# Attention block with RMS-normalised rotary heads and a gated multi-layer feed-forward

A Trainium2 kernel in raw Bass, and a series of changes to it. Each change is traced through the code, then its result is given.

A preamble projects queries, keys and values for the first tokens on the tensor engine, squares the queries and keys and takes the inverse roots of their variances on the scalar engine, and applies the rotary tables on the vector engine, using PSUM banks 0–7 and the `prep` and `held` buffers. `direct_rows` writes the first two head groups of the first chunk into `ka` and `qa`; the rows for later groups and chunks go through `parts` to DRAM scratch by gpsimd DMAs and come back through loads on the sync queue. The steps of each of the four chunks compute logits in PSUM tiles, take `Exp` into `probs` and accumulate outputs in `O_BANK`, while feed-forward work for the previous chunk uses `MIX_BANK`. A flag `wide` selects a path that subtracts row maxima. Every cross-engine order comes from explicit semaphore counts.

## The inputs

The reference program's inputs, by name, type and shape:

~~~text
L0_attn_x: float32 [2, 1024, 128]
L0_attn_w_qkv: float32 [128, 384]
L0_attn_q_scale: float32 [8]
L0_attn_k_scale: float32 [8]
L0_attn_w_proj: float32 [128, 128]
L0_attn_b_proj: float32 [128]
L0_ffn_w1_w: float32 [512, 128]
L0_ffn_w1_s: float32 [512]
L0_ffn_w2_w: float32 [512, 128]
L0_ffn_w2_s: float32 [512]
L0_ffn_h1_w: float32 [512, 512]
L0_ffn_h1_s: float32 [512]
L0_ffn_h2_w: float32 [512, 512]
L0_ffn_h2_s: float32 [512]
L0_ffn_w3_w: float32 [128, 512]
L0_ffn_w3_s: float32 [128]
~~~

## The kernel

This version passes the check below. Parts that the changes do not touch are left out, as marked.

~~~python
from contextlib import ExitStack
import numpy as np
import concourse.bass as bass
from concourse import mybir
F32 = mybir.dt.float32
F32R = mybir.dt.float32r
BF16 = mybir.dt.bfloat16
I32 = mybir.dt.int32
ALU = mybir.AluOpType
ACT = mybir.ActivationFunctionType
AX = mybir.AxisListType
P = 128
BATCH, SEQ, DIM = 2, 1024, 128
HEADS, HD = 16, 8
TOK = BATCH * SEQ
HID = 512
CH = 512
NCH = TOK // CH
TILES = CH // P
HG = 4
NG = HEADS // HG
KT = SEQ // P
STEPS = NG * KT
BLOCKS = CH // 32
PARTS = 2
QROWS = PARTS * PARTS * HD
MPARTS = 3
HM = HID // P
VW = HD + 1
EPS_RMS, EPS_LN = 1e-6, 1e-5
LOGIT_BOUND = 60.0
MIX_FIRST = 19
MIX_CHUNK = 20
CHAIN_CHUNK = 29
C_S1, C_S2, C_H1, C_H2, C_W3 = 0, 4, 8, 12, 16
C_Q, C_QS, C_K, C_KS = 17, 18, 19, 20
C_QLOW, C_KLOW = 21, 22
NCOL = 23
C_S2H = NCOL
STORED = 16 * PARTS
LOADED = 16 * 3
ROWS_ONLY = 16 * 2
SHIFTED = 16 * HG
WARM = 8
KEEP_WARM = (5, 6, 2, 10, 2, 3)
WARM_STEPS = {28: 7}
UP_SLOTS = (14, 16, 18, 20, 22, 24, 27, 28)
GATE_STEPS = (8, 10, 12, 15)
GATE_SLOTS = (21, 26, 32, 32)
HIDDEN_SLOTS = ((33, 36, 40, 42), (44, 48, 51, 52))
GELU_STEPS = (20, 26)
GELU_TILES = (((0,), (1,), (2,), (3,)), ((0, 1), (2, 3)))
ACTS = HM + len(GELU_TILES[0]) + len(GELU_TILES[1])
HELD_STEPS = (2, 14, 18, 19, 20, 22, 25, 29)
SPLIT_SLOTS = ((42, 42, 42, 43), (52, 52, 54, 55))
X_SLOT, DOWN_SLOT, Y_SLOT = 12, 56, 59
PROJ_SLOT = 5
Q, K, QS, KS, V = range(5)
W_AT = {K: 0, KS: P, Q: 2 * P, QS: 3 * P, V: 4 * P}
DIRECT = {0: 2, 2: 3, 4: 4, 8: 6, 12: 7}
LATE = ((1, Q), (2, K), (2, Q), (3, K), (3, Q))
TASKS = (("v", 1), ("proj", 0), ("swap", 0), ("var", 0),
# ... lines 63 to 66 left out
TASK_SLOTS = (5, 10, 18, 22, 23, 26, 30, 31, 34, 38, 40, 42, 46, 48, 50, 54, 56, 59, 62)
V_PAIR = 7
SQUARE_PAIRS = (11, 23, 31, 43, 51)
RINV_PAIRS = (22, 30, 38, 49, 57)
# ... lines 71 to 79 left out
TILE_SWAPS = (43, 54)
TILE_OF = tiles_in_turn(TILE_SWAPS)
def gelu_count(layer, i):
    return HM + sum(len(GELU_TILES[n]) for n in range(layer)) + i + 1
def wait(eng, sem, count):
    if isinstance(count, int) and count <= 0:
        return
    eng.wait_ge(sem, count)
def build(nc, x_t, x_n, w_qkv, cols, scale_rows, bias, w_proj, w1, w2, h1, h2, w3, tables, means, eye, out):
    ctx = ExitStack()
    with ctx:
        def sb(name, shape, dt):
            return ctx.enter_context(nc.sbuf_tensor(name, shape, dt))
        def sem(name):
            return ctx.enter_context(nc.semaphore(name))
        q_scr = nc.dram_tensor("q_scr", [HEADS * QROWS, TOK], F32).ap()
        k_scr = nc.dram_tensor("k_scr", [HEADS * QROWS, TOK], F32).ap()
        m_scr = nc.dram_tensor("m_scr", [MPARTS, HEADS, TOK], BF16).ap()
# ... lines 98 to 133 left out
        NW = 2 * HID + 2 * HM * HID + HM * P
        W1, W2, H1, H2, W3 = 0, HID, 2 * HID, 2 * HID + HM * HID, 2 * HID + 2 * HM * HID
        STAGE = HM * HID
# ... lines 137 to 141 left out
        w_lo = sb("w_lo", [P, NW], F32R)
        x_hi = sb("x_hi", [P, CH], F32R)
        x_lo = sb("x_lo", [P, CH], F32R)
        g_hi = sb("g_hi", [P, HM, CH], F32R)
        g_lo = sb("g_lo", [P, HM, CH], F32R)
        h1_raw, h2_raw = ffn[:, 0:STAGE], sb("h2_raw", [P, STAGE], F32)
        w_raw = ffn[:, 0:H1 + HM * P]
        prep = probs[:].rearrange("p a h q -> p (a h q)")
        sq_k, sq_q, rinv_q, rot_q, sq_k1 = (prep[:, i * CH:(i + 1) * CH] for i in range(5))
        held = [ffn[:, STAGE + i * CH:STAGE + (i + 1) * CH] for i in range(8)]
        h_k, h_q, h_k1, rinv_k1, rot_k1, rinv_k, rot_k = held[0:7]
        late_sets = (held[5:8], held[2:5])
        MT = HG * TILES
        spread = r1[:].rearrange("p t c -> p (t c)")
        neg_max, max_res, max_parts = spread[:, 0:MT], spread[:, MT:2 * MT], spread[:, 2 * MT:5 * MT]
        max_padded = spread[:, 2 * MT:2 * MT + P]
        max_row = spread[0:MPARTS * MT, 2 * P:2 * P + P // 2].bitcast(BF16)
        part16 = spread[:, 3 * P:3 * P + MT // 2].bitcast(BF16)
        ps = ctx.enter_context(nc.psum_tensor("ps", [P, 8, CH], F32))
        O_BANK, MIX_BANK = 6, 7
# ... lines 162 to 172 left out
        in_h2 = sem("in_h2")
        in_w123 = sem("in_w123")
        consts = sem("consts")
        v_ones = sem("v_ones")
        ones_set = sem("ones_set")
        half_set = sem("half_set")
        o_rows_set = sem("o_rows_set")
        warm_set = sem("warm_set")
        qk_proj = sem("qk_proj")
        v_proj = sem("v_proj")
        sq_done = sem("sq_done")
        late_sq = sem("late_square_done")
        var_ready = sem("var_ready")
        ln_done = sem("ln_done")
        rinv_done = sem("rinv_done")
        rot_done = sem("rot_done")
# ... lines 189 to 241 left out
        R_PROJ, R_X, R_DOWN, R_Y = 0, 2, 4, 5
        G_ATTN, G_X, G_SPLIT, G_Y = 0, 2, 4, 6
        HT = TILES // 2
        HC = CH // 2
        def parts_of(t, at):
            return parts[:, t % 2].rearrange("p a (i q) -> p i a q", i=2)[:, at]
        def strips(scr, g):
            return scr.rearrange("(j r) t -> j r t", j=HG)[:, bass.ds(HD * PARTS * PARTS * g, HD * PARTS * PARTS)]
        def s_tile(u):
            return ps[:, 2 * TILE_OF[u]:2 * TILE_OF[u] + 2, :]
        @block.sync
        def _(sp):
            def load_x(t):
                sp.dma_start(xT[:, t * CH:(t + 1) * CH], x_t[:, t * CH:(t + 1) * CH]).then_inc(in_x[t], 16)
            def load_tables(n, t0, t1):
                sp.dma_start(rope_t[:, :, t0:t1], tables.rearrange("p (a t) -> p a t", a=2)[:, :, t0:t1]).then_inc(in_rope[n], 16)
            sp.dma_start(wq[:, 0:2 * P], w_qkv[:, 0:2 * P]).then_inc(in_wk, 16)
            load_tables(0, 0, HC)
            sp.dma_start(wq[:, 2 * P:4 * P], w_qkv[:, 2 * P:4 * P]).then_inc(in_wq, 16)
            load_tables(1, HC, CH)
# ... lines 262 to 270 left out
            def stored_rows(k_tiles, q_tiles):
                for t in k_tiles:
                    sp.wait_ge(k_out[t], STORED)
                for t in q_tiles:
                    sp.wait_ge(q_out[t], STORED)
            def load_rows(dst, scr, g, t0, count, signal):
                sp.dma_start(dst.bitcast(F32), strips(scr, g)[:, :, bass.ds(t0, count)]).then_inc(signal, 16)
            def load_group(c, g, shifted=False, values=True, free=True):
                slot = g % 2
                if free:
# ... lines 281 to 301 left out
            with sp.If(wide == 1):
# ... lines 303 to 307 left out
                for g in range(2):
                    load_group(0, g, shifted=True, values=False, free=False)
                sp.wait_ge(v_evac, 2)
                load_group(0, 2, shifted=True)
                load_group(0, 3, shifted=True)
# ... lines 313 to 317 left out
                sp.wait_ge(max_stored, 16 * MPARTS * NG * NCH)
                sp.wait_ge(v_evac, 4)
                with sp.Fori(1, NCH) as c:
                    for g in range(NG):
                        load_group(c, g, shifted=True)
            with sp.If(wide == 0):
                sp.wait_ge(v_evac, 2)
                stored_rows((0, 1), (0,))
                load_group(0, 2)
# ... lines 327 to 331 left out
                stored_rows((2, 3), (2, 3))
                sp.wait_ge(v_evac, 4)
                with sp.Fori(2, NCH) as c:
                    for g in range(NG):
                        load_group(c, g)
            for hf in range(2):
                sp.wait_ge(last_y, hf + 1)
                t0 = (NCH - 1) * TILES + hf * HT
                sp.dma_start(out.rearrange("(t p) c -> p t c", p=P)[:, t0:t0 + HT, :], yo[:, hf * HT:(hf + 1) * HT, :]).then_inc(last_stored, 16)
            sp.wait_ge(last_stored, 32)
        @block.gpsimd
        def _(pool):
            pool.memset(v_all[:], 1.0).then_inc(v_ones, 1)
            pool.memset(ones_k[:], 1.0).then_inc(ones_set, 1)
            pool.memset(mhalf[:], -0.5).then_inc(half_set, 1)
            pool.wait_ge(half_set, 1)
            def stage(dst, src, blocks, signal):
                pool.dma_start(dst.rearrange("p (k o) -> p k o", k=blocks), src.rearrange("(k p) o -> p k o", p=P)).then_inc(signal, 16)
            def store(n, t, at):
                rows = (k_scr, q_scr)[at][:, t * CH:(t + 1) * CH].rearrange("(r b a) t -> r b a t", b=PARTS, a=PARTS)
                for i in range(PARTS):
                    pool.wait_ge(parts_done, PARTS * n + i + 1)
                    pool.dma_start((rows[:, i, :, :], rows[:, :, i, :])[at],
                                 parts_of(t, at)[:, i:i + 1, :].bitcast(F32).to_broadcast([P, PARTS, CH])).then_inc((k_out, q_out)[at][t], 16)
            pool.wait_ge(qk_proj, 4)
            stage(h1_raw, h1, HM, in_h1)
            store(0, 0, 0)
            store(1, 0, 1)
            stage(h2_raw, h2, HM, in_h2)
            store(2, 1, 0)
            pool.wait_ge(h1_taken, 1)
            stage(w_raw[:, W1:W1 + HID], w1, 1, in_w123)
            stage(w_raw[:, W2:W2 + HID], w2, 1, in_w123)
            stage(w_raw[:, 2 * HID:2 * HID + HM * P], w3, HM, in_w123)
            store(3, 1, 1)
            store(4, 2, 0)
            store(5, 2, 1)
            store(6, 3, 0)
            store(7, 3, 1)
            def rsqrt(n):
                pool.wait_ge(var1, n + 1)
                pool.tensor_tensor(rs[:], ve[:], mhalf[:], ALU.pow).then_inc(rstd, 1)
            def finish(c):
                rsqrt(2 * c)
                rsqrt(2 * c + 1)
                pool.wait_ge(y_ready, c + 1)
                pool.dma_start(out.rearrange("(t p) c -> p t c", p=P)[:, bass.ds(c * TILES, TILES), :], yo).then_inc(stored, 16)
                pool.wait_ge(stored, 16 * (c + 1))
                pool.nop().then_inc(yo_free, 1)
            pool.nop().then_inc(yo_free, 1)
            with pool.Fori(0, NCH - 1) as c:
                finish(c)
            for n in range(4):
                tiles = slice((n % 2) * HT, (n % 2 + 1) * HT)
                pool.wait_ge(last_var, n + 1)
                pool.tensor_tensor(rs[:, tiles], ve[:, tiles], mhalf[:, tiles], ALU.pow).then_inc(last_rstd, 1)
        @block.tensor
        def _(pe):
            def proj(i, bank, t):
                return pe.matmul(bank, wq[:, W_AT[i]:W_AT[i] + P], xT[:, t * CH:(t + 1) * CH], start=True, stop=True)
            def proj_half(i, bank, hf):
                return pe.matmul(bank, wq[:, W_AT[i]:W_AT[i] + P], xT[:, hf * HC:(hf + 1) * HC], start=True, stop=True)
            def project_v(bank, t):
                for i in range(TILES):
                    mm = pe.matmul(bank[:, i * P:(i + 1) * P], xT[:, t * CH + i * P:t * CH + (i + 1) * P], wq[:, W_AT[V]:W_AT[V] + P],
                                   start=True, stop=True)
                return mm
            def variance(bank, squares):
                return pe.matmul(bank, mean8[:], squares, start=True, stop=True)
            def logits(c, step, pair, shifted):
                g, kt = divmod(step, KT)
                slot = g % 2
                if isinstance(c, int) and g < 2 and not shifted:
                    if pair == 0 and step in DIRECT:
                        pe.wait_ge(direct, DIRECT[step])
                elif kt == 0 and pair == 0:
                    if isinstance(c, int):
                        loads = ROWS_ONLY + LOADED * (g // 2) if shifted else LOADED
                    else:
                        loads = (ROWS_ONLY if shifted else 0) + LOADED * (2 * c + g // 2)
                    pe.wait_ge(aug_in[slot], loads)
                    if shifted:
                        pe.wait_ge(shift_in[slot], SHIFTED * (2 * c + g // 2 + 1))
                u = 2 * step + pair
                before = max(v for v in range(-2 * STEPS, u) if TILE_OF[v % (2 * STEPS)] == TILE_OF[u])
                if before >= 0 or not isinstance(c, int):
                    pe.wait_ge(exp_done, 64 * c + before + 1)
                for i in range(2):
                    rows = slice(32 * (2 * pair + i), 32 * (2 * pair + i) + QROWS)
                    mm = pe.matmul(s_tile(u)[:, i, :], ka[rows, slot, kt * P:(kt + 1) * P], qa[rows, slot, :], start=True, stop=not shifted)
                    if shifted:
                        m_rows = slice(rows.start, rows.start + MPARTS)
                        mm = pe.matmul(s_tile(u)[:, i, :], ones_k[m_rows, :], qm[m_rows, slot, :], start=False, stop=True)
                mm.then_inc(qk_ready, 1)
# ... lines 426 to 453 left out
            def w_at(col0):
                return w_hi[:, col0:col0 + P], w_lo[:, col0:col0 + P]
            def up(base, c, i, passes):
# ... lines 457 to 462 left out
                mm.then_inc(mix_ready, 1)
            def from_tiles(bank, c, layer, w_of, first, passes):
                for k in range(HM):
                    if first:
# ... lines 467 to 471 left out
            def hidden(base, c, layer, m, passes):
                from_tiles(mix(base), c, layer, lambda k: (H1, H2)[layer] + k * HID + m * P, m == 0, passes)
            def down(base, c, passes):
                from_tiles(mix(base), c, 2, lambda k: W3 + k * P, True, passes)
# ... lines 476 to 495 left out
            def first_task(n):
                kind, i = TASKS[n]
                bank = mix(0)
                if n == 0:
                    pe.wait_ge(rot_done, 8)
                if kind == "flag":
                    pe.wait_ge(w_split, 1)
                    mm = pe.matmul(bank[0:1, 0:1], ve[:, 0:1], ones_c[:], start=True, stop=True)
                elif kind == "v":
                    mm = project_v(bank, i)
                elif kind == "var":
                    pe.wait_ge(late_sq, i + 1)
                    mm = variance(bank, late_sets[i % 2][0])
                else:
                    t, of = LATE[i]
                    pe.wait_ge(in_x[t], 16)
                    mm = proj(of + (QS if kind == "swap" else 0), bank, t)
                mm.then_inc(mix_ready, 1)
            def first_chunk(shifted):
                use[0], given = 0, 0
                for step in range(STEPS):
                    if step == 1:
                        pe.wait_ge(rot_done, 7)
                    logits(0, step, 0, shifted)
                    logits(0, step, 1, shifted)
                    if 2 * step in TASK_SLOTS:
                        first_task(TASK_SLOTS.index(2 * step))
                    if step == 1:
                        pe.wait_ge(o_rows_set, 1)
                    if step == KT // 2 + 1:
                        pe.wait_ge(v_evac, 2)
                    if step:
                        values(0, step - 1)
                    if 2 * step + 1 in TASK_SLOTS:
                        first_task(TASK_SLOTS.index(2 * step + 1))
                assert use[0] == len(TASKS) == MIX_FIRST
            def keep_warm(count):
                for _ in range(count):
                    pe.matmul(ps[:, MIX_BANK, :], warm[:, 0:P], warm[:], start=True, stop=True)
            def chunk(c, passes, shifted):
                base = MIX_CHUNK * (c - 1) + MIX_FIRST
                use[0], given = 0, 0
                for step in range(STEPS):
                    logits(c, step, 0, shifted)
                    if passes and step in WARM_STEPS:
                        pe.wait_ge(mix_free, base + use[0])
                        keep_warm(WARM_STEPS[step])
                    logits(c, step, 1, shifted)
                    ffn_at(base, c - 1, 2 * step, passes)
                    if step and step not in HELD_STEPS:
                        for done in range(given, step):
                            values(c, done)
                        given = step
                    elif not step:
                        values(c - 1, STEPS - 1)
                    ffn_at(base, c - 1, 2 * step + 1, passes)
# ... lines 552 to 609 left out
            for _ in range(WARM):
                pe.matmul(ps[:, MIX_BANK, :], warm[:, 0:P], warm[:], start=True, stop=True)
            pe.wait_ge(in_wk, 16)
            pe.wait_ge(in_x_first, 16)
            proj_half(K, ps[:, 0, 0:HC], 0).then_inc(qk_proj, 1)
            proj_half(KS, ps[:, 1, 0:HC], 0).then_inc(qk_proj, 1)
            pe.wait_ge(in_means, 16)
            pe.wait_ge(sq_done, 1)
            variance(ps[:, 5, 0:HC], sq_k[:, 0:HC]).then_inc(var_ready, 1)
            pe.wait_ge(in_wq, 16)
            pe.wait_ge(in_x[0], 16)
            proj(Q, ps[:, 2, :], 0).then_inc(qk_proj, 1)
            proj(QS, ps[:, 3, :], 0).then_inc(qk_proj, 1)
            pe.wait_ge(sq_done, 2)
            pe.wait_ge(rot_done, 2)
            variance(ps[:, 0, :], sq_q).then_inc(var_ready, 1)
            pe.wait_ge(in_x[1], 16)
            proj(K, ps[:, MIX_BANK, :], 1).then_inc(qk_proj, 1)
            proj_half(K, ps[:, 4, 0:HC], 1).then_inc(qk_proj, 1)
            pe.wait_ge(ln_done, 1)
            proj_half(KS, ps[:, 5, 0:HC], 1).then_inc(qk_proj, 1)
            proj(KS, ps[:, O_BANK, :], 1).then_inc(qk_proj, 1)
            pe.wait_ge(in_wv, 16)
            project_v(ps[:, 1, :], 0).then_inc(v_proj, 1)
            pe.wait_ge(ln_done, 2)
            pe.wait_ge(sq_done, 3)
            variance(ps[:, 0, :], sq_k1).then_inc(var_ready, 1)
            pe.wait_ge(v_evac, 1)
            pe.wait_ge(sq_done, 4)
            variance(ps[:, 1, 0:HC], sq_k[:, HC:CH]).then_inc(var_ready, 1)
            pe.wait_ge(bound_flag, 1)
            wide = pe.value_load(flags_i[0:1, 0:1], min_val=0, max_val=1)
            pe.wait_ge(rot_done, 4)
            pe.wait_ge(ln_done, 4)
            def row_maxima(n):
                pe.wait_ge(max_in, 16 * 2 * (n + 1))
                for u in range(MT):
                    h, t = divmod(u, TILES)
                    if u >= 3:
                        pe.wait_ge(max_taken, MT * n + u - 2)
                    rows = slice(32 * h, 32 * h + QROWS)
                    for i in range(2):
                        mm = pe.matmul(s_tile(u)[:, i, :], qa[rows, 0, t * P:(t + 1) * P],
                                       ka[rows, 0, i * CH:(i + 1) * CH], start=True, stop=True)
                    mm.then_inc(max_logits, 1)
                pe.wait_ge(max_split, n + 2)
                pe.transpose(ps[:, MIX_BANK, 0:P], max_padded, ident[:]).then_inc(max_turned, 1)
            with pe.If(wide == 0):
                first_chunk(False)
# ... lines 659 to 666 left out
            with pe.Else():
                pe.wait_ge(in_res, 64)
                pe.wait_ge(rot_done, 8)
                pe.wait_ge(ln_done, 4)
                with pe.Fori(0, NG) as n:
                    row_maxima(n)
# ... lines 673 to 679 left out
                    row_maxima(n)
                pe.wait_ge(max_rows, NG * NCH)
                later_chunks(4, True)
        @block.scalar
        def _(act):
            act.dma_start(xT[:, 0:HC], x_t[:, 0:HC]).then_inc(in_x_first, 16)
            act.dma_start(col[:, 0:NCOL], cols).then_inc(in_cols, 16)
            act.dma_start(mean8[:], means).then_inc(in_means, 16)
            act.dma_start(xT[:, HC:CH], x_t[:, HC:CH]).then_inc(in_x[0], 16)
            act.dma_start(srow[:], scale_rows).then_inc(in_scales, 16)
            act.preload_act_table_set("natural_log_exp_and_others")
            act.wait_ge(consts, 1)
            def square(bank, dst):
                nc.scalar.activation(dst, bank, ACT.Square).then_inc(sq_done, 1)
            def logarithm(n, bank, dst):
                act.wait_ge(var_ready, n)
                nc.scalar.activation(dst, bank, ACT.Ln, bias=eps_c[:]).then_inc(ln_done, 1)
            def inverse_root(ln, dst):
                act.wait_ge(ln_done, ln)
                nc.scalar.activation(dst, dst, ACT.Exp, scale=-0.5).then_inc(rinv_done, 1)
            def copy_v(t, bank):
                for i in range(TILES):
                    ins = nc.scalar.copy(v_all[:, 0, :, t * TILES + i, :, 0:HD],
                                         bank[:, i * P:(i + 1) * P].rearrange("p (g h d) -> p g h d", g=NG, h=HG))
                ins.then_inc(v_evac, 1)
            act.wait_ge(qk_proj, 1)
            square(ps[:, 0, 0:HC], sq_k[:, 0:HC])
            logarithm(1, ps[:, 5, 0:HC], rinv_k[:, 0:HC])
            inverse_root(1, rinv_k[:, 0:HC])
            act.wait_ge(qk_proj, 3)
            square(ps[:, 2, :], sq_q)
            logarithm(2, ps[:, 0, :], rinv_q)
            inverse_root(2, rinv_q)
            act.wait_ge(qk_proj, 5)
            square(ps[:, MIX_BANK, :], sq_k1)
            act.wait_ge(qk_proj, 6)
            square(ps[:, 4, 0:HC], sq_k[:, HC:CH])
            act.wait_ge(v_ones, 1)
            act.wait_ge(v_proj, 1)
            copy_v(0, ps[:, 1, :])
            logarithm(3, ps[:, 0, :], rinv_k1)
            logarithm(4, ps[:, 1, 0:HC], rinv_k[:, HC:CH])
            inverse_root(4, rinv_k[:, HC:CH])
            inverse_root(3, rinv_k1)
            def late_v(n):
                act.wait_ge(mix_ready, n + 1)
                copy_v(1, ps[:, MIX_BANK, :])
                act.wait_ge(v_evac, 2)
                act.nop().then_inc(mix_free, 1)
            def late_square(n):
                act.wait_ge(mix_ready, TASKS.index(("proj", n)) + 1)
                if n >= 2:
                    act.wait_ge(parts_done, PARTS * (n + 2))
                nc.scalar.activation(late_sets[n % 2][0], ps[:, MIX_BANK, :], ACT.Square).then_inc(late_sq, 1)
            def late_inverse_root(n):
                at = TASKS.index(("var", n))
                dst = late_sets[n % 2][0]
                act.wait_ge(mix_ready, at + 1)
                nc.scalar.activation(dst, ps[:, MIX_BANK, :], ACT.Ln, bias=eps_c[:]).then_inc(mix_free, 1)
                act.wait_ge(mix_free, at + 1)
                nc.scalar.activation(dst, dst, ACT.Exp, scale=-0.5).then_inc(rinv_done, 1)
            def exp(c, u):
                step, pair = divmod(u, 2)
                act.wait_ge(qk_ready, 64 * c + u + 1)
                if pair == 0:
                    wait(act, pv_done, 32 * c + step - 3)
                nc.scalar.activation(probs[:, step % 4, 2 * pair:2 * pair + 2, :], s_tile(u), ACT.Exp).then_inc(exp_done, 1)
            def gate(c, m):
                act.wait_ge(pre_ready, ACTS * c + m + 1)
                nc.scalar.activation(act_o[:, m * CH:(m + 1) * CH], pre_a[:, m * CH:(m + 1) * CH], ACT.Tanh, scale=0.5).then_inc(act_done, 1)
            def gelu(c, layer):
                for i, tiles in enumerate(GELU_TILES[layer]):
                    act.wait_ge(pre_ready, ACTS * c + gelu_count(layer, i))
                    cols = slice(tiles[0] * CH, (tiles[-1] + 1) * CH)
                    nc.scalar.activation(act_o[:, cols], pre_a[:, cols], ACT.Gelu).then_inc(act_done, 1)
            for u in range(2 * STEPS):
                exp(0, u)
                if u == V_PAIR:
                    late_v(TASKS.index(("v", 1)))
                if u in SQUARE_PAIRS:
                    late_square(SQUARE_PAIRS.index(u))
                if u in RINV_PAIRS:
                    late_inverse_root(RINV_PAIRS.index(u))
            act.preload_act_table_set("exp_and_others")
# ... lines 764 to 772 left out
            for hf in range(2):
                act.wait_ge(last_ready, R_X + hf + 1)
                nc.scalar.copy(x_hi[:, hf * HC:(hf + 1) * HC], ps[:, hf, 0:HC]).then_inc(last_x_high, 1)
            for m in range(HM):
                act.wait_ge(last_up, 2 * m + 1)
                nc.scalar.activation(act_o[:, m * CH:(m + 1) * CH], ps[:, 2 * m, :], ACT.Silu, scale=col[:, C_S1 + m:C_S1 + m + 1]).then_inc(last_act, 1)
            act.preload_act_table(ACT.Gelu)
            for layer in range(2):
                for m in range(HM):
                    act.wait_ge(last_hidden, HM * layer + m + 1)
                    act.wait_ge(last_split, HM * layer + m + 1)
                    nc.scalar.activation(act_o[:, m * CH:(m + 1) * CH], ps[:, HM * layer + m, :], ACT.Gelu,
                                         scale=col[:, (C_H1, C_H2)[layer] + m:(C_H1, C_H2)[layer] + m + 1]).then_inc(last_act, 1)
            act.wait_ge(last_act, 3 * HM)
            for m in range(HM // 2, HM):
                nc.scalar.copy(g_hi[:, m, :], act_o[:, m * CH:(m + 1) * CH]).then_inc(last_high_act, 1)
        @block.vector
        def _(dve):
            links = [0]
            def link(ins, base):
                links[0] += 1
                ins.then_inc(chain, 1)
                dve.wait_ge(chain, base + links[0])
            nc.vector.memset(warm[:], 0.0).then_inc(warm_set, 1)
            nc.vector.memset(eps_c[:], EPS_RMS)
            nc.vector.memset(ones_c[:], 1.0).then_inc(consts, 1)
            dve.wait_ge(in_cols, 16)
            link(nc.vector.tensor_scalar(col[:, C_Q:C_QS + 1], col[:, C_Q:C_QS + 1], HD ** -0.5, None, ALU.mult), 0)
            nc.vector.tensor_scalar(col[:, C_S2H:C_S2H + HM], col[:, C_S2:C_S2 + HM], 0.5, None, ALU.mult)
            dve.wait_ge(in_scales, 16)
            for i in range(2):
                ins = nc.vector.tensor_reduce(flags[:, i:i + 1], srow[:, i * HD:(i + 1) * HD], AX.X, ALU.max, apply_absolute_value=True)
# ... lines 805 to 807 left out
            nc.vector.tensor_copy(flags_i[:, 0:1], flags[:, 3:4]).then_inc(bound_flag, 1)
            dve.wait_ge(in_rope[0], 16)
            def turned_by(bank, of, t, dst):
                table, at = ((cosT, (C_Q, C_K)), (sinT, (C_QS, C_KS)))[of >= QS]
                half = (t % 2) * CH
                return nc.vector.scalar_tensor_tensor(out=dst, in0=bank, scalar=col[:, at[of % 2]:at[of % 2] + 1],
                                                      in1=table[:, half:half + CH], op0=ALU.mult, op1=ALU.mult)
            def turned_half(bank, of, hf, dst):
                table, at = ((cosT, (C_Q, C_K)), (sinT, (C_QS, C_KS)))[of >= QS]
                return nc.vector.scalar_tensor_tensor(out=dst, in0=bank, scalar=col[:, at[of % 2]:at[of % 2] + 1],
                                                      in1=table[:, hf * HC:(hf + 1) * HC], op0=ALU.mult, op1=ALU.mult)
            def rope_of(count, h, rot, rinv, n):
                dve.wait_ge(rot_done, count)
                link(nc.vector.tensor_tensor(h, h, rot, ALU.add), 0)
                dve.wait_ge(rinv_done, n)
                link(nc.vector.tensor_tensor(h, h, rinv, ALU.mult), 0)
            written = [0]
            def direct_rows(h, lo, n, g, low, dst):
                src = spread[:, 0:n]
                wait(dve, direct, written[0])
                written[0] += 1
                link(nc.vector.stream_shuffle(src, h[:, lo:lo + n], [HD * g + m // 4 for m in range(32)]), 0)
                link(nc.vector.tensor_copy(x_hi[:, 0:n], src), 0)
                nc.vector.scalar_tensor_tensor(out=dst, in0=x_hi[:, 0:n].bitcast(F32), scalar=col[:, low:low + 1], in1=src,
                                               op0=ALU.mult, op1=ALU.add).then_inc(direct, 1)
            def rows_parts(n, t, at, h):
                if t >= 2:
                    dve.wait_ge((k_out, q_out)[at][t - 2], STORED)
                dst = parts_of(t, at)
                nc.vector.tensor_copy(dst[:, 0, :], h).then_inc(parts_done, 1)
                dve.wait_ge(parts_done, PARTS * n + 1)
                nc.vector.tensor_tensor(dst[:, 1, :], h, dst[:, 0, :].bitcast(F32), ALU.subtract).then_inc(parts_done, 1)
            first, second = slice(0, HC), slice(HC, CH)
            dve.wait_ge(qk_proj, 2)
            turned_half(ps[:, 1, first], KS, 0, rot_k[:, first]).then_inc(rot_done, 1)
            dve.wait_ge(sq_done, 1)
            turned_half(ps[:, 0, first], K, 0, h_k[:, first]).then_inc(rot_done, 1)
            rope_of(2, h_k[:, first], rot_k[:, first], rinv_k[:, first], 1)
            direct_rows(h_k, 0, HC, 0, C_KLOW, ka[:, 0, first])
            dve.wait_ge(in_rope[1], 16)
            dve.wait_ge(qk_proj, 4)
            turned_by(ps[:, 3, :], QS, 0, rot_q).then_inc(rot_done, 1)
            dve.wait_ge(sq_done, 2)
            turned_by(ps[:, 2, :], Q, 0, h_q).then_inc(rot_done, 1)
            rope_of(4, h_q, rot_q, rinv_q, 2)
            direct_rows(h_q, 0, CH, 0, C_QLOW, qa[:, 0])
            dve.wait_ge(qk_proj, 8)
            dve.wait_ge(in_rope[2], 16)
            turned_by(ps[:, O_BANK, :], KS, 1, rot_k1).then_inc(rot_done, 1)
            dve.wait_ge(rot_done, 5)
            nc.vector.memset(ps[:, O_BANK, :], 0.0).then_inc(o_rows_set, 1)
            turned_half(ps[:, 5, first], KS, 1, rot_k[:, second]).then_inc(rot_done, 1)
            dve.wait_ge(sq_done, 4)
            turned_half(ps[:, 4, first], K, 1, h_k[:, second]).then_inc(rot_done, 1)
            rope_of(7, h_k[:, second], rot_k[:, second], rinv_k[:, second], 3)
            direct_rows(h_k, HC, HC, 0, C_KLOW, ka[:, 0, second])
            turned_by(ps[:, MIX_BANK, :], K, 1, h_k1).then_inc(rot_done, 1)
            rope_of(8, h_k1, rot_k1, rinv_k1, 4)
            direct_rows(h_k1, 0, CH, 0, C_KLOW, ka[:, 0, CH:SEQ])
            direct_rows(h_k, 0, CH, 1, C_KLOW, ka[:, 1, 0:CH])
            direct_rows(h_q, 0, CH, 1, C_QLOW, qa[:, 1])
            direct_rows(h_k1, 0, CH, 1, C_KLOW, ka[:, 1, CH:SEQ])
            rows_parts(0, 0, 0, h_k)
            rows_parts(1, 0, 1, h_q)
            rows_parts(2, 1, 0, h_k1)
            use = [0]
            def mixed(base):
                n = use[0]
                use[0] += 1
                dve.wait_ge(mix_ready, base + n + 1)
                return n
            mix_bank = ps[:, MIX_BANK, :]
            def turn_o(c, g):
                dve.wait_ge(pv_done, KT * (4 * c + g + 1))
                nc.vector.transpose(o_tok[:, g % 2, :], ps[:, O_BANK, :]).then_inc(o_copied, 1)
                dve.wait_ge(o_copied, 4 * c + g + 1)
            def normalise(cb, g, blocks=slice(0, BLOCKS)):
                o = o_tok[:, g % 2, :].rearrange("p (b r) -> p b r", r=32)[:, blocks]
                link(nc.vector.reciprocal(rden[:, blocks], o[:, :, HD]), cb)
# ... lines 887 to 909 left out
            def split(cb, src, hi, lo):
                link(nc.vector.tensor_copy(hi, src), cb)
                return nc.vector.tensor_tensor(lo, src, hi.bitcast(F32), ALU.subtract)
# ... lines 913 to 919 left out
            def split_x(base, cb):
                n = mixed(base)
                split(cb, mix_bank, x_hi[:], x_lo[:]).then_inc(mix_free, 1)
                dve.wait_ge(mix_free, base + n + 1)
                dve.nop().then_inc(xs_ready, 1)
# ... lines 925 to 936 left out
            def split_tile(cb, m):
                cols_m = act_o[:, m * CH:(m + 1) * CH]
                return split(cb, cols_m, g_hi[:, m, :], g_lo[:, m, :])
# ... lines 940 to 948 left out
            def scale_y(base, c):
                n = mixed(base)
                nc.vector.tensor_scalar(yT, mix_bank, col[:, C_W3:C_W3 + 1], None, ALU.mult).then_inc(mix_free, 1)
                dve.wait_ge(mix_free, base + n + 1)
                dve.nop().then_inc(yT_ready, 1)
# ... lines 954 to 983 left out
            def late_products(n):
# ... lines 985 to 987 left out
                dve.wait_ge(late_sq, n + 1)
                turned_by(mix_bank, of, t, h).then_inc(mix_free, 1)
            def late_swap(n):
                t, of = LATE[n]
                k = mixed(0)
                use[0] += 1
                turned_by(mix_bank, of + QS, t, late_sets[n % 2][2]).then_inc(mix_free, 1)
                dve.wait_ge(mix_free, k + 1)
            def late_sum(n):
                h, rot = late_sets[n % 2][1:]
                link(nc.vector.tensor_tensor(h, h, rot, ALU.add), 0)
# ... lines 999 to 1004 left out
            def late_v(t):
                k = mixed(0)
                for i in range(TILES):
                    ins = nc.vector.tensor_copy(v_all[:, t // 2, :, (t % 2) * TILES + i, :, 0:HD],
                                                mix_bank[:, i * P:(i + 1) * P].rearrange("p (g h d) -> p g h d", g=NG, h=HG))
                ins.then_inc(mix_free, 1)
                dve.wait_ge(mix_free, k + 1)
                dve.nop().then_inc(v_evac, 1)
            w_max = stats[:].rearrange("p t s -> p (t s)")
            def split_weights(raw, at, n):
# ... lines 1015 to 1017 left out
            def largest_low(i, at, n):
                return nc.vector.tensor_reduce(w_max[:, i:i + 1], w_lo[:, at:at + n].bitcast(F32), AX.X, ALU.max, apply_absolute_value=True)
            def turn_group(g):
                turn_o(0, g)
                link(normalise(0, g), 0)
            def first_chunk():
                half = HM * HID // 2
                use[0] = 1
                def split_half(raw, at, i):
                    return split_weights(raw[:, i * half:(i + 1) * half], at + i * half, half)
                late_products(0)
                turn_group(0)
                late_swap(0)
                dve.wait_ge(in_h1, 16)
                split_half(h1_raw, H1, 0)
                split_half(h1_raw, H1, 1).then_inc(h1_taken, 1)
                dve.wait_ge(in_h2, 16)
                split_half(h2_raw, H2, 0)
                late_products(1)
                dve.wait_ge(in_res, 64)
                link(nc.vector.tensor_tensor(xb[:], xb[:], bias_b[:, None, :].to_broadcast([P, NCH * TILES, P]), ALU.add), 0)
                late_swap(1)
                late_sum(0)
                late_rows(0)
                link(split_half(h2_raw, H2, 1), 0)
                late_products(2)
                turn_group(1)
                late_swap(2)
                late_sum(1)
                late_rows(1)
                dve.wait_ge(h1_taken, 1)
                largest_low(0, H1, HM * HID)
                late_sum(2)
                late_v(2)
                late_rows(2)
                late_products(3)
                largest_low(1, H2, HM * HID)
                late_swap(3)
                dve.wait_ge(in_w123, 48)
                split_weights(w_raw[:, 0:2 * HID], W1, 2 * HID)
                turn_group(2)
                link(split_weights(w_raw[:, 2 * HID:2 * HID + HM * P], W3, HM * P), 0)
                late_products(4)
                late_sum(3)
                late_swap(4)
                largest_low(2, W1, 2 * HID)
                link(largest_low(3, W3, HM * P), 0)
                nc.vector.tensor_reduce(ve[:, 0:1], w_max[:, 0:4], AX.X, ALU.max).then_inc(w_split, 1)
                late_rows(3)
                late_sum(4)
                late_rows(4)
                late_v(3)
                mixed(0)
                link(nc.vector.tensor_scalar(flags[:, 0:1], mix_bank[0:1, 0:1], 0.0, None, ALU.not_equal), 0)
                link(nc.vector.scalar_tensor_tensor(out=flags[:, 2:3], in0=flags[:, 3:4], scalar=2.0, in1=flags[:, 0:1], op0=ALU.mult, op1=ALU.max), 0)
                nc.vector.tensor_copy(flags_i[:, 1:2], flags[:, 2:3]).then_inc(lo_flag, 1)
                dve.nop().then_inc(mix_free, 1)
                assert use[0] == MIX_FIRST
            def chunk(c, base, cb):
                for step in range(STEPS):
                    g, kt = divmod(step, KT)
                    ffn_at(base, cb, c - 1, 2 * step)
                    if kt == 0 and g:
                        turn_o(c, g - 1)
                        link(normalise(cb, g - 1), cb)
                    if step == 0:
                        turn_attention(c - 1, cb)
                    ffn_at(base, cb, c - 1, 2 * step + 1)
            def max_link(ins, n, k):
                ins.then_inc(max_chain, 1)
                dve.wait_ge(max_chain, 5 * n + k)
            def row_maxima(n):
                for u in range(MT):
                    dve.wait_ge(max_logits, MT * n + u + 1)
                    ins = nc.vector.tensor_reduce(neg_max[:, u:u + 1], s_tile(u).rearrange("p a q -> p (a q)"), AX.X, ALU.max, negate=True)
                    ins.then_inc(max_taken, 1)
                dve.wait_ge(max_taken, MT * (n + 1))
                src = neg_max
                for i in range(MPARTS):
                    max_link(nc.vector.tensor_copy(part16, src), n, 2 * i + 1)
                    if i < MPARTS - 1:
                        nc.vector.tensor_copy(max_parts[:, i * MT:(i + 1) * MT], part16)
                        max_link(nc.vector.tensor_tensor(max_res, src, part16, ALU.subtract), n, 2 * i + 2)
                    else:
                        nc.vector.tensor_copy(max_parts[:, i * MT:(i + 1) * MT], part16).then_inc(max_split, 1)
                    src = max_res
                dve.wait_ge(max_turned, n + 1)
                nc.vector.tensor_copy(max_row, ps[0:MPARTS * MT, MIX_BANK, 0:P]).then_inc(max_rows, 1)
                dve.wait_ge(max_stored, 16 * MPARTS * (n + 1))
            wide = dve.value_load(flags_i[0:1, 0:1], min_val=0, max_val=1)
# ... lines 1108 to 1159 left out
            for hf in range(2):
                dve.wait_ge(last_x_high, hf + 1)
                nc.vector.tensor_tensor(half_of(x_lo, hf), ps[:, hf, 0:HC], half_of(x_hi, hf).bitcast(F32), ALU.subtract).then_inc(last_given, 1)
            for m in range(HM):
                a = act_o[:, m * CH:(m + 1) * CH]
# ... lines 1165 to 1175 left out
            for hf in range(2):
                nc.vector.tensor_scalar(half_of(yT, hf), half_of(ps[:, 0, :], hf), col[:, C_W3:C_W3 + 1], None, ALU.mult).then_inc(last_given, 1)
            for hf in range(2):
                dve.wait_ge(last_ready, R_Y + hf + 1)
# ... lines 1180 to 1183 left out
def kernel(**inputs):
# ... lines 1185 to 1216 left out
    for name, v in arrays.items():
        v = np.ascontiguousarray(v)
        sent[f"in_{name}"] = v
        args.append(nc.dram_tensor(f"in_{name}", v.shape, mybir.dt.from_np(v.dtype), kind="ExternalInput").ap())
    out = nc.dram_tensor("out_y", (TOK, DIM), F32, kind="ExternalOutput").ap()
# ... lines 1222 to 1225 left out
~~~

## The check

Each version is built for the chip and then run in the instruction-level simulator with its race detector on. The run must end, and the outputs must be finite and agree with the reference within bounds. A version can fail by a data race (a PSUM bank conflict among them), a semaphore race, a deadlock, NaN or inf, wrong values, a read of memory that it has not written, or a refusal by the build. The simulator fills memory that was never written with NaN and refuses most reads of bytes that still belong to an earlier tile.

## Change 1, to the kernel above

~~~diff
--- before.py
+++ after.py
@@ -147,9 +147,9 @@
         h1_raw, h2_raw = ffn[:, 0:STAGE], sb("h2_raw", [P, STAGE], F32)
         w_raw = ffn[:, 0:H1 + HM * P]
         prep = probs[:].rearrange("p a h q -> p (a h q)")
-        sq_k, sq_q, rinv_q, rot_q, sq_k1 = (prep[:, i * CH:(i + 1) * CH] for i in range(5))
+        sq_k, rinv_k, rot_k, sq_q, rinv_q, rot_q, sq_k1 = (prep[:, i * CH:(i + 1) * CH] for i in range(7))
         held = [ffn[:, STAGE + i * CH:STAGE + (i + 1) * CH] for i in range(8)]
-        h_k, h_q, h_k1, rinv_k1, rot_k1, rinv_k, rot_k = held[0:7]
+        h_k, h_q, h_k1, rinv_k1, rot_k1 = held[0:5]
         late_sets = (held[5:8], held[2:5])
         MT = HG * TILES
         spread = r1[:].rearrange("p t c -> p (t c)")
@@ -516,6 +516,7 @@
                 for step in range(STEPS):
                     if step == 1:
                         pe.wait_ge(rot_done, 7)
+                        pe.wait_ge(ln_done, 4)
                     logits(0, step, 0, shifted)
                     logits(0, step, 1, shifted)
                     if 2 * step in TASK_SLOTS:
@@ -615,32 +616,32 @@
             proj_half(KS, ps[:, 1, 0:HC], 0).then_inc(qk_proj, 1)
             pe.wait_ge(in_means, 16)
             pe.wait_ge(sq_done, 1)
-            variance(ps[:, 5, 0:HC], sq_k[:, 0:HC]).then_inc(var_ready, 1)
+            variance(ps[:, 0, HC:CH], sq_k[:, 0:HC]).then_inc(var_ready, 1)
             pe.wait_ge(in_wq, 16)
             pe.wait_ge(in_x[0], 16)
             proj(Q, ps[:, 2, :], 0).then_inc(qk_proj, 1)
             proj(QS, ps[:, 3, :], 0).then_inc(qk_proj, 1)
             pe.wait_ge(sq_done, 2)
-            pe.wait_ge(rot_done, 2)
-            variance(ps[:, 0, :], sq_q).then_inc(var_ready, 1)
+            variance(ps[:, 5, :], sq_q).then_inc(var_ready, 1)
             pe.wait_ge(in_x[1], 16)
             proj(K, ps[:, MIX_BANK, :], 1).then_inc(qk_proj, 1)
             proj_half(K, ps[:, 4, 0:HC], 1).then_inc(qk_proj, 1)
-            pe.wait_ge(ln_done, 1)
-            proj_half(KS, ps[:, 5, 0:HC], 1).then_inc(qk_proj, 1)
+            proj_half(KS, ps[:, 4, HC:CH], 1).then_inc(qk_proj, 1)
             proj(KS, ps[:, O_BANK, :], 1).then_inc(qk_proj, 1)
             pe.wait_ge(in_wv, 16)
+            pe.wait_ge(rot_done, 2)
             project_v(ps[:, 1, :], 0).then_inc(v_proj, 1)
-            pe.wait_ge(ln_done, 2)
+            pe.wait_ge(ln_done, 1)
             pe.wait_ge(sq_done, 3)
             variance(ps[:, 0, :], sq_k1).then_inc(var_ready, 1)
-            pe.wait_ge(v_evac, 1)
+            pe.wait_ge(ln_done, 2)
             pe.wait_ge(sq_done, 4)
-            variance(ps[:, 1, 0:HC], sq_k[:, HC:CH]).then_inc(var_ready, 1)
+            variance(ps[:, 5, 0:HC], sq_k[:, HC:CH]).then_inc(var_ready, 1)
             pe.wait_ge(bound_flag, 1)
             wide = pe.value_load(flags_i[0:1, 0:1], min_val=0, max_val=1)
             pe.wait_ge(rot_done, 4)
-            pe.wait_ge(ln_done, 4)
+            pe.wait_ge(v_evac, 1)
+            pe.wait_ge(ln_done, 3)
             def row_maxima(n):
                 pe.wait_ge(max_in, 16 * 2 * (n + 1))
                 for u in range(MT):
@@ -704,11 +705,11 @@
                 ins.then_inc(v_evac, 1)
             act.wait_ge(qk_proj, 1)
             square(ps[:, 0, 0:HC], sq_k[:, 0:HC])
-            logarithm(1, ps[:, 5, 0:HC], rinv_k[:, 0:HC])
+            logarithm(1, ps[:, 0, HC:CH], rinv_k[:, 0:HC])
             inverse_root(1, rinv_k[:, 0:HC])
             act.wait_ge(qk_proj, 3)
             square(ps[:, 2, :], sq_q)
-            logarithm(2, ps[:, 0, :], rinv_q)
+            logarithm(2, ps[:, 5, :], rinv_q)
             inverse_root(2, rinv_q)
             act.wait_ge(qk_proj, 5)
             square(ps[:, MIX_BANK, :], sq_k1)
@@ -718,9 +719,8 @@
             act.wait_ge(v_proj, 1)
             copy_v(0, ps[:, 1, :])
             logarithm(3, ps[:, 0, :], rinv_k1)
-            logarithm(4, ps[:, 1, 0:HC], rinv_k[:, HC:CH])
+            logarithm(4, ps[:, 5, 0:HC], rinv_k[:, HC:CH])
             inverse_root(4, rinv_k[:, HC:CH])
-            inverse_root(3, rinv_k1)
             def late_v(n):
                 act.wait_ge(mix_ready, n + 1)
                 copy_v(1, ps[:, MIX_BANK, :])
@@ -754,6 +754,8 @@
                     nc.scalar.activation(act_o[:, cols], pre_a[:, cols], ACT.Gelu).then_inc(act_done, 1)
             for u in range(2 * STEPS):
                 exp(0, u)
+                if u == 0:
+                    inverse_root(3, rinv_k1)
                 if u == V_PAIR:
                     late_v(TASKS.index(("v", 1)))
                 if u in SQUARE_PAIRS:
@@ -856,7 +858,7 @@
             turned_by(ps[:, O_BANK, :], KS, 1, rot_k1).then_inc(rot_done, 1)
             dve.wait_ge(rot_done, 5)
             nc.vector.memset(ps[:, O_BANK, :], 0.0).then_inc(o_rows_set, 1)
-            turned_half(ps[:, 5, first], KS, 1, rot_k[:, second]).then_inc(rot_done, 1)
+            turned_half(ps[:, 4, second], KS, 1, rot_k[:, second]).then_inc(rot_done, 1)
             dve.wait_ge(sq_done, 4)
             turned_half(ps[:, 4, first], K, 1, h_k[:, second]).then_inc(rot_done, 1)
             rope_of(7, h_k[:, second], rot_k[:, second], rinv_k[:, second], 3)
~~~

The change moves `rinv_k` and `rot_k` from `held` into `prep`, reassigns PSUM halves among the preamble variances and projections, and issues `inverse_root(3, rinv_k1)` after `exp(0, 0)`. Two things are to be checked: whether `rope_of` is done with `rinv_k[:, second]` and `rot_k[:, second]` before `exp` writes those bytes of `probs`, and whether `rinv_done` reaches 4 on both `wide` paths without needing `rinv_k1` first.

`rinv_k` now holds columns 512–1023 of `prep`, and `exp(0, 0)` writes `probs[:, 0, 0:2, :]`, columns 0–1023. Of vector's counts its `qk_ready` needs `direct` 2 and `rot_done` 4, while `rope_of(7, ...)` runs after both, so the first place is unordered. `rinv_done` stands at 3 until `exp(0, 0)`. With `wide == 1` that `exp` sits behind `row_maxima`, which needs `max_taken` from a vector engine parked on `rinv_done` 4. Both faults need `exp(0, 0)`, which follows scalar's preamble, and in the preamble a third is met first.

There `square(ps[:, 0, 0:HC], sq_k[:, 0:HC])` raises `sq_done` to 1. On that count PE issues `variance(ps[:, 0, HC:CH], sq_k[:, 0:HC])`. On the same count, with `qk_proj` 2, vector issues `turned_half(ps[:, 0, first], K, 0, h_k[:, first])`. PE asks for `rot_done` 2 only before `project_v`, and `qk_proj` 2 precedes the variance, so neither waits for the other.

The columns differ, but the bank is 0 for both. The Trainium skill's page "PSUM — Partial Sum Buffer" counts this as a collision whatever the columns, and the read can return wrong data.

Verdict: it fails with a data race.

Result: the version failed with a data race.

~~~text
PsumBankConflict: PSUM bank conflict (core 0): DVE READ(ps) and the earlier PE WRITE(ps) both use PSUM bank 0, partitions 0-31, and nothing orders them: the earlier instruction is PE instruction #11 and engine DVE is only synchronized with PE instructions through #10. Two engines may not access one 2048-byte PSUM bank within the same 32-partition quadrant at the same time, reads included and whether or not their bytes overlap (here partitions 0-127 on PE and 0-127 on DVE): the bank is one single-ported RAM per partition and the hardware does not arbitrate. On trn2 the NEFF runs to completion and NRT reports TRAINIUM_NC_ERROR_TYPE_PSUM_COLLISION (NRT_EXEC_COMPLETED_WITH_ERR, code 1004), a colliding read can return corrupted data and a colliding Activation or DVE write is mostly dropped; measured for every pairing of a PE write, an Activation read or write and a DVE read or write in one block, clean across quadrants and across banks. Order the two with a semaphore wait, or put them on different banks. (neuron-cc's scheduler fences such pairs, in a pass concourse does not run; Tile serializes the accesses to each PSUM bank.)
[cut]
~~~

## Change 2, to the kernel above

~~~diff
--- before.py
+++ after.py
@@ -357,8 +357,8 @@
             stage(h1_raw, h1, HM, in_h1)
             store(0, 0, 0)
             store(1, 0, 1)
+            store(2, 1, 0)
             stage(h2_raw, h2, HM, in_h2)
-            store(2, 1, 0)
             pool.wait_ge(h1_taken, 1)
             stage(w_raw[:, W1:W1 + HID], w1, 1, in_w123)
             stage(w_raw[:, W2:W2 + HID], w2, 1, in_w123)
@@ -511,6 +511,11 @@
                     pe.wait_ge(in_x[t], 16)
                     mm = proj(of + (QS if kind == "swap" else 0), bank, t)
                 mm.then_inc(mix_ready, 1)
+            def keep_warm(count, bank=MIX_BANK):
+                for _ in range(count):
+                    pe.matmul(ps[:, bank, :], warm[:, 0:P], warm[:], start=True, stop=True)
+            def zero_rows(count):
+                keep_warm(count, O_BANK)
             def first_chunk(shifted):
                 use[0], given = 0, 0
                 for step in range(STEPS):
~~~

The change issues `store(2, 1, 0)` ahead of the `h2_raw` staging, and adds an earlier `keep_warm` with a bank argument plus a `zero_rows` helper. Two things are to be checked: whether `parts_done` reaches the counts of `store(2, 1, 0)` without anything that waits on `in_h2`, and whether every executed call of `keep_warm` or `zero_rows` binds to a definition that accepts its arguments.

`store(2, 1, 0)` waits for `parts_done` 5 and 6. The calls `rows_parts(0, 0, 0, h_k)`, `rows_parts(1, 0, 1, h_q)` and `rows_parts(2, 1, 0, h_k1)` give two increments each, all in the vector preamble. Their wait on a stored tile applies only for `t >= 2`, and here `t` is 0, 0 and 1. Vector's `dve.wait_ge(in_h2, 16)` stands in its `first_chunk`, after the preamble. Count 6 therefore arrives with `h2_raw` unstaged. Gpsimd then issues `stage(h2_raw, h2, HM, in_h2)`, still ahead of `pool.wait_ge(h1_taken, 1)`, and `in_h2` gets its 16.

Both definitions of `keep_warm` are in the tensor block, and the later `def keep_warm(count):` rebinds the name before `chunk` is called. `keep_warm(WARM_STEPS[step])` passes one argument, which that definition takes, and its matmuls go to `MIX_BANK`. `zero_rows` would hand two arguments to it, but the name is new in this diff, and the diff adds a definition and no call. No call meets the wrong signature.

Verdict: it passes the check.

Result: the version passed the check.

## Change 3, to the kernel above

~~~diff
--- before.py
+++ after.py
@@ -147,9 +147,9 @@
         h1_raw, h2_raw = ffn[:, 0:STAGE], sb("h2_raw", [P, STAGE], F32)
         w_raw = ffn[:, 0:H1 + HM * P]
         prep = probs[:].rearrange("p a h q -> p (a h q)")
-        sq_k, sq_q, rinv_q, rot_q, sq_k1 = (prep[:, i * CH:(i + 1) * CH] for i in range(5))
+        sq_k, rinv_k, rot_k, sq_q, rinv_q, rot_q, sq_k1 = (prep[:, i * CH:(i + 1) * CH] for i in range(7))
         held = [ffn[:, STAGE + i * CH:STAGE + (i + 1) * CH] for i in range(8)]
-        h_k, h_q, h_k1, rinv_k1, rot_k1, rinv_k, rot_k = held[0:7]
+        h_k, h_q, h_k1, rinv_k1, rot_k1 = held[0:5]
         late_sets = (held[5:8], held[2:5])
         MT = HG * TILES
         spread = r1[:].rearrange("p t c -> p (t c)")
@@ -720,7 +720,6 @@
             logarithm(3, ps[:, 0, :], rinv_k1)
             logarithm(4, ps[:, 1, 0:HC], rinv_k[:, HC:CH])
             inverse_root(4, rinv_k[:, HC:CH])
-            inverse_root(3, rinv_k1)
             def late_v(n):
                 act.wait_ge(mix_ready, n + 1)
                 copy_v(1, ps[:, MIX_BANK, :])
@@ -754,6 +753,8 @@
                     nc.scalar.activation(act_o[:, cols], pre_a[:, cols], ACT.Gelu).then_inc(act_done, 1)
             for u in range(2 * STEPS):
                 exp(0, u)
+                if u == 0:
+                    inverse_root(3, rinv_k1)
                 if u == V_PAIR:
                     late_v(TASKS.index(("v", 1)))
                 if u in SQUARE_PAIRS:
~~~

The change places `rinv_k` and `rot_k` in `prep` instead of `held`, and moves `inverse_root(3, rinv_k1)` from the preamble to just after `exp(0, 0)`. Two things are to be checked: whether `rinv_done` can reach 4 on both `wide` paths with that order, and whether the second halves of `rinv_k` and `rot_k` are consumed before the first `exp` calls write the same part of `probs`.

`inverse_root` for 1, 2 and 4 gives `rinv_done` 3, and the fourth increment now follows `exp(0, 0)`. With `wide == 0` that `exp` needs `direct` 2 and arrives. With `wide == 1` PE must pass `row_maxima`, whose tile `u == 3` waits for `max_taken`; vector is parked in `rope_of(8, h_k1, rot_k1, rinv_k1, 4)`, and scalar is parked on `qk_ready`. That circle is a fault of that path alone.

`rinv_k` is columns 512–1023 of `prep`, so `inverse_root(4, rinv_k[:, HC:CH])` writes columns 768–1023 of `probs`. `exp(0, 0)` writes `probs[:, 0, 0:2, :]`, columns 0–1023, after only `qk_ready` 1. PE gives that count after `direct` 2, `rot_done` 4 and `ln_done` 4. The chain covers `logarithm(4, ...)` but not the `inverse_root(4, ...)` behind it, and `rinv_done` 3 is in no wait of it.

Both writes of `probs` are on scalar, but its queue does not make an instruction wait until the one before it has finished, so they are unordered at the first `exp`, which only `wide == 0` reaches directly. The harm on a chip is real: `rope_of(7, ...)` reads `rinv_k[:, second]` after `direct` 2 and can multiply by exponentials.

Verdict: it fails with a data race.

Result: the version failed with a data race.

~~~text
RaceCondition: Single-core race (core 0)
WRITE(probs) without proper synchronization with prior op WRITE(probs) which is Activation instruction #20, but this WRITE is only synchronized with Activation instructions through #19.
Prior Instruction I-5059 : ACT Activation wait:S[ln_done]>=4 out=[dt.float32@probs_set+768:[[8192, 128], [1, 256]]] in=[dt.float32@probs_set+768:[[8192, 128], [1, 256]], 0, -0.5, 0] func=ActivationFunctionType.Exp  update:S[rinv_done]++1
Current Instruction I-5061 : ACT Activation wait:S[qk_ready]>=1 out=[dt.float32@probs_set:[[8192, 128], [1, 1024]]] in=[dt.float32@ps_set:[[4096, 128], [1, 1024]], 0, 1, 0] func=ActivationFunctionType.Exp  update:S[exp_done]++1
~~~

## Change 4, on top of change 2

~~~diff
--- before.py
+++ after.py
@@ -44,6 +44,7 @@
 WARM = 8
 KEEP_WARM = (5, 6, 2, 10, 2, 3)
 WARM_STEPS = {28: 7}
+ZERO_ROWS = 2
 UP_SLOTS = (14, 16, 18, 20, 22, 24, 27, 28)
 GATE_STEPS = (8, 10, 12, 15)
 GATE_SLOTS = (21, 26, 32, 32)
@@ -176,7 +177,6 @@
         v_ones = sem("v_ones")
         ones_set = sem("ones_set")
         half_set = sem("half_set")
-        o_rows_set = sem("o_rows_set")
         warm_set = sem("warm_set")
         qk_proj = sem("qk_proj")
         v_proj = sem("v_proj")
@@ -341,6 +341,8 @@
             sp.wait_ge(last_stored, 32)
         @block.gpsimd
         def _(pool):
+            pool.dma_start(col[:, 0:NCOL], cols).then_inc(in_cols, 16)
+            pool.dma_start(srow[:], scale_rows).then_inc(in_scales, 16)
             pool.memset(v_all[:], 1.0).then_inc(v_ones, 1)
             pool.memset(ones_k[:], 1.0).then_inc(ones_set, 1)
             pool.memset(mhalf[:], -0.5).then_inc(half_set, 1)
@@ -522,11 +524,14 @@
                     if step == 1:
                         pe.wait_ge(rot_done, 7)
                     logits(0, step, 0, shifted)
+                    if step == 0:
+                        keep_warm(2, 3)
                     logits(0, step, 1, shifted)
                     if 2 * step in TASK_SLOTS:
                         first_task(TASK_SLOTS.index(2 * step))
                     if step == 1:
-                        pe.wait_ge(o_rows_set, 1)
+                        pe.wait_ge(rot_done, 5)
+                        zero_rows(ZERO_ROWS)
                     if step == KT // 2 + 1:
                         pe.wait_ge(v_evac, 2)
                     if step:
@@ -534,9 +539,6 @@
                     if 2 * step + 1 in TASK_SLOTS:
                         first_task(TASK_SLOTS.index(2 * step + 1))
                 assert use[0] == len(TASKS) == MIX_FIRST
-            def keep_warm(count):
-                for _ in range(count):
-                    pe.matmul(ps[:, MIX_BANK, :], warm[:, 0:P], warm[:], start=True, stop=True)
             def chunk(c, passes, shifted):
                 base = MIX_CHUNK * (c - 1) + MIX_FIRST
                 use[0], given = 0, 0
@@ -625,23 +627,23 @@
             pe.wait_ge(in_x[0], 16)
             proj(Q, ps[:, 2, :], 0).then_inc(qk_proj, 1)
             proj(QS, ps[:, 3, :], 0).then_inc(qk_proj, 1)
+            proj_half(K, ps[:, 4, 0:HC], 1).then_inc(qk_proj, 1)
+            pe.wait_ge(ln_done, 1)
+            proj_half(KS, ps[:, 5, 0:HC], 1).then_inc(qk_proj, 1)
             pe.wait_ge(sq_done, 2)
             pe.wait_ge(rot_done, 2)
             variance(ps[:, 0, :], sq_q).then_inc(var_ready, 1)
             pe.wait_ge(in_x[1], 16)
             proj(K, ps[:, MIX_BANK, :], 1).then_inc(qk_proj, 1)
-            proj_half(K, ps[:, 4, 0:HC], 1).then_inc(qk_proj, 1)
-            pe.wait_ge(ln_done, 1)
-            proj_half(KS, ps[:, 5, 0:HC], 1).then_inc(qk_proj, 1)
             proj(KS, ps[:, O_BANK, :], 1).then_inc(qk_proj, 1)
             pe.wait_ge(in_wv, 16)
             project_v(ps[:, 1, :], 0).then_inc(v_proj, 1)
             pe.wait_ge(ln_done, 2)
             pe.wait_ge(sq_done, 3)
-            variance(ps[:, 0, :], sq_k1).then_inc(var_ready, 1)
+            variance(ps[:, 0, 0:HC], sq_k[:, HC:CH]).then_inc(var_ready, 1)
             pe.wait_ge(v_evac, 1)
             pe.wait_ge(sq_done, 4)
-            variance(ps[:, 1, 0:HC], sq_k[:, HC:CH]).then_inc(var_ready, 1)
+            variance(ps[:, 1, :], sq_k1).then_inc(var_ready, 1)
             pe.wait_ge(bound_flag, 1)
             wide = pe.value_load(flags_i[0:1, 0:1], min_val=0, max_val=1)
             pe.wait_ge(rot_done, 4)
@@ -688,10 +690,8 @@
         @block.scalar
         def _(act):
             act.dma_start(xT[:, 0:HC], x_t[:, 0:HC]).then_inc(in_x_first, 16)
-            act.dma_start(col[:, 0:NCOL], cols).then_inc(in_cols, 16)
+            act.dma_start(xT[:, HC:CH], x_t[:, HC:CH]).then_inc(in_x[0], 16)
             act.dma_start(mean8[:], means).then_inc(in_means, 16)
-            act.dma_start(xT[:, HC:CH], x_t[:, HC:CH]).then_inc(in_x[0], 16)
-            act.dma_start(srow[:], scale_rows).then_inc(in_scales, 16)
             act.preload_act_table_set("natural_log_exp_and_others")
             act.wait_ge(consts, 1)
             def square(bank, dst):
@@ -713,19 +713,19 @@
             inverse_root(1, rinv_k[:, 0:HC])
             act.wait_ge(qk_proj, 3)
             square(ps[:, 2, :], sq_q)
+            act.wait_ge(qk_proj, 5)
+            square(ps[:, 4, 0:HC], sq_k[:, HC:CH])
             logarithm(2, ps[:, 0, :], rinv_q)
             inverse_root(2, rinv_q)
-            act.wait_ge(qk_proj, 5)
+            act.wait_ge(qk_proj, 7)
             square(ps[:, MIX_BANK, :], sq_k1)
-            act.wait_ge(qk_proj, 6)
-            square(ps[:, 4, 0:HC], sq_k[:, HC:CH])
             act.wait_ge(v_ones, 1)
             act.wait_ge(v_proj, 1)
             copy_v(0, ps[:, 1, :])
-            logarithm(3, ps[:, 0, :], rinv_k1)
-            logarithm(4, ps[:, 1, 0:HC], rinv_k[:, HC:CH])
-            inverse_root(4, rinv_k[:, HC:CH])
-            inverse_root(3, rinv_k1)
+            logarithm(3, ps[:, 0, 0:HC], rinv_k[:, HC:CH])
+            inverse_root(3, rinv_k[:, HC:CH])
+            logarithm(4, ps[:, 1, :], rinv_k1)
+            inverse_root(4, rinv_k1)
             def late_v(n):
                 act.wait_ge(mix_ready, n + 1)
                 copy_v(1, ps[:, MIX_BANK, :])
@@ -859,22 +859,21 @@
             dve.wait_ge(qk_proj, 8)
             dve.wait_ge(in_rope[2], 16)
             turned_by(ps[:, O_BANK, :], KS, 1, rot_k1).then_inc(rot_done, 1)
-            dve.wait_ge(rot_done, 5)
-            nc.vector.memset(ps[:, O_BANK, :], 0.0).then_inc(o_rows_set, 1)
             turned_half(ps[:, 5, first], KS, 1, rot_k[:, second]).then_inc(rot_done, 1)
-            dve.wait_ge(sq_done, 4)
+            dve.wait_ge(sq_done, 3)
             turned_half(ps[:, 4, first], K, 1, h_k[:, second]).then_inc(rot_done, 1)
             rope_of(7, h_k[:, second], rot_k[:, second], rinv_k[:, second], 3)
             direct_rows(h_k, HC, HC, 0, C_KLOW, ka[:, 0, second])
+            dve.wait_ge(sq_done, 4)
             turned_by(ps[:, MIX_BANK, :], K, 1, h_k1).then_inc(rot_done, 1)
             rope_of(8, h_k1, rot_k1, rinv_k1, 4)
             direct_rows(h_k1, 0, CH, 0, C_KLOW, ka[:, 0, CH:SEQ])
+            rows_parts(0, 0, 0, h_k)
+            rows_parts(1, 0, 1, h_q)
             direct_rows(h_k, 0, CH, 1, C_KLOW, ka[:, 1, 0:CH])
             direct_rows(h_q, 0, CH, 1, C_QLOW, qa[:, 1])
+            rows_parts(2, 1, 0, h_k1)
             direct_rows(h_k1, 0, CH, 1, C_KLOW, ka[:, 1, CH:SEQ])
-            rows_parts(0, 0, 0, h_k)
-            rows_parts(1, 0, 1, h_q)
-            rows_parts(2, 1, 0, h_k1)
             use = [0]
             def mixed(base):
                 n = use[0]
~~~

The change replaces the `O_BANK` memset with zero matmuls, adds warming matmuls on bank 3, moves two loads to gpsimd, and reorders preamble projections, squares, variances and row writes. Two things are to be checked: whether `zero_rows` runs after the last read of the projection in `O_BANK` and before `values` writes there, and whether each renumbered `qk_proj`, `sq_done`, `ln_done` and `rinv_done` wait names its producer.

`turned_by(ps[:, O_BANK, :], KS, 1, rot_k1)` reads the projection in `O_BANK` and is the fifth `rot_done` increment. At step 1 PE passes `rot_done` 7 and 5, then runs `zero_rows(ZERO_ROWS)`: two `start=True` matmuls of the zero `warm` over the bank. `values(0, step - 1)` follows on PE, where matmuls complete in program order. With the second `keep_warm` removed, the two-argument calls bind. `keep_warm(2, 3)` runs after PE's `rot_done` 4, so vector's read of bank 3, the third increment, is over; the tiles go in turn, so bank 3 is in the one that `logits(0, 0, 1, shifted)` fills next. The scalar queue's loads of `col` and `srow` are gone, so each keeps one load.

The K and KS halves now give `qk_proj` 5 and 6, and `MIX_BANK` and `O_BANK` give 7 and 8. Scalar squares bank 4 after 5, as `sq_done` 3, and `MIX_BANK` after 7, as 4. PE takes `sq_k[:, HC:CH]` after 3 and `sq_k1` after 4, so `logarithm(3, ...)` reads bank 0, and `logarithm(4, ...)` reads bank 1, emptied at `v_evac` 1. `rinv_done` 3 is `rinv_k[:, HC:CH]` and 4 is `rinv_k1`, as the two `rope_of` calls ask. Vector reads bank 4 after `sq_done` 3 and `MIX_BANK` after 4.

Verdict: it passes the check.

Result: the version passed the check.

## Change 5, on top of change 4

~~~diff
--- before.py
+++ after.py
@@ -864,16 +864,15 @@
             turned_half(ps[:, 4, first], K, 1, h_k[:, second]).then_inc(rot_done, 1)
             rope_of(7, h_k[:, second], rot_k[:, second], rinv_k[:, second], 3)
             direct_rows(h_k, HC, HC, 0, C_KLOW, ka[:, 0, second])
-            dve.wait_ge(sq_done, 4)
             turned_by(ps[:, MIX_BANK, :], K, 1, h_k1).then_inc(rot_done, 1)
             rope_of(8, h_k1, rot_k1, rinv_k1, 4)
             direct_rows(h_k1, 0, CH, 0, C_KLOW, ka[:, 0, CH:SEQ])
+            direct_rows(h_k, 0, CH, 1, C_KLOW, ka[:, 1, 0:CH])
+            direct_rows(h_q, 0, CH, 1, C_QLOW, qa[:, 1])
+            direct_rows(h_k1, 0, CH, 1, C_KLOW, ka[:, 1, CH:SEQ])
             rows_parts(0, 0, 0, h_k)
             rows_parts(1, 0, 1, h_q)
-            direct_rows(h_k, 0, CH, 1, C_KLOW, ka[:, 1, 0:CH])
-            direct_rows(h_q, 0, CH, 1, C_QLOW, qa[:, 1])
             rows_parts(2, 1, 0, h_k1)
-            direct_rows(h_k1, 0, CH, 1, C_KLOW, ka[:, 1, CH:SEQ])
             use = [0]
             def mixed(base):
                 n = use[0]
~~~

The change removes the `sq_done` wait at 4 before the `MIX_BANK` turn into `h_k1`, and puts the three `rows_parts` calls after all `direct_rows` calls. Two things are to be checked: whether the scalar engine's square of `MIX_BANK` is ordered before that turn by the remaining waits, and whether `direct` and `parts_done` still count up in the order that `DIRECT` and `store` expect.

In the version it starts from, scalar issues `square(ps[:, MIX_BANK, :], sq_k1)` as `sq_done` 4, then `copy_v(0, ps[:, 1, :])`, `logarithm(3, ...)` and `inverse_root(3, rinv_k[:, HC:CH])`, which raises `rinv_done` to 3. Vector waits for `rinv_done` 3 inside `rope_of(7, ...)`, ahead of `turned_by(ps[:, MIX_BANK, :], K, 1, h_k1)`. The Trainium skill's page "PSUM — Partial Sum Buffer" states that ScalarE's queue is strict FIFO, so the square has left `MIX_BANK` when that count is seen. The projection in `MIX_BANK`, `qk_proj` 7, is covered by vector's earlier wait for 8.

The seven `direct_rows` calls keep their order: first K half, Q, second K half and `ka[:, 0, CH:SEQ]` give 1 to 4, and the group-1 calls give 5, 6 and 7. `DIRECT` asks for 2, 3, 4, 6 and 7, which name the same rows. The three `rows_parts` calls keep their order and give `parts_done` 1–2, 3–4 and 5–6, which `store(0, 0, 0)`, `store(1, 0, 1)` and `store(2, 1, 0)` await. No `direct_rows` call waits for a store, and the `rows_parts` calls have `t < 2`, so the later position closes no circle.

Verdict: it passes the check.

Result: the version passed the check.
